# A change to a kernel

A Trainium2 kernel in Tile for eight cores. Each change is traced through the code before it is run; then its result is given, and at the end why.

## The inputs

From the reference program:

~~~python
kernel_name = 'mk_adj_ffn_d1_adj_r2_f22177'
~~~

The reference program's inputs, by name, type and shape, before any split over the cores:

~~~text
x: bfloat16 [2048, 256]
adj: bfloat16 [2048, 2048]
L0_gnn_W_sa: bfloat16 [256, 256]
L0_gnn_a_sa: bfloat16 [1, 512]
L0_gnn_W_gcnb: bfloat16 [256, 256]
L0_gnn_b_gcnb: bfloat16 [256]
L0_gnn_Wa: bfloat16 [1, 512]
L0_gnn_ba: bfloat16 [1]
L0_gnn_Wb: bfloat16 [1, 512]
L0_gnn_bb: bfloat16 [1]
L0_ffn_ln1_g: bfloat16 [256]
L0_ffn_ln1_b: bfloat16 [256]
L0_ffn_ln2_g: bfloat16 [256]
L0_ffn_ln2_b: bfloat16 [256]
L0_ffn_wq: bfloat16 [256, 256]
L0_ffn_bq: bfloat16 [256]
L0_ffn_wk: bfloat16 [256, 256]
L0_ffn_bk: bfloat16 [256]
L0_ffn_wv: bfloat16 [256, 256]
L0_ffn_bv: bfloat16 [256]
L0_ffn_wo: bfloat16 [256, 256]
L0_ffn_bo: bfloat16 [256]
L0_ffn_router_w: bfloat16 [256, 8]
L0_ffn_router_b: bfloat16 [8]
L0_ffn_w1: bfloat16 [8, 256, 1024]
L0_ffn_b1: bfloat16 [8, 1024]
L0_ffn_w2: bfloat16 [8, 1024, 256]
L0_ffn_b2: bfloat16 [8, 256]
~~~

## The kernel

This version passes the check below.

~~~python
import numpy as np
import concourse.bass as bass
import ml_dtypes
from concourse import mybir
F32 = mybir.dt.float32
F16 = mybir.dt.float16
BF = mybir.dt.bfloat16
U32 = mybir.dt.uint32
ALU = mybir.AluOpType
AF = mybir.ActivationFunctionType
AX = mybir.AxisListType
G8 = [list(range(8))]
EPS = 1e-5
CAP = 410.0
def input_shard_spec():
    s8 = ("core_a", "core_b", "hbm")
    return {"x": (s8, None), "adj": (s8, None)}
def kernel(tc, ins, outs):
    nc = tc.nc
    out = outs[0]
    V, S, T, P, Y = nc.vector, nc.scalar, nc.tensor, nc.gpsimd, nc.sync
    I = {k.replace("L0_gnn_", "").replace("L0_ffn_", ""): v for k, v in ins.items()}
    eye = np.eye(128, dtype=np.float32)
    lt_np = np.zeros((8, 8, 128), np.float16)
    for c in range(8):
        lt_np[c, 0:c, :] = 1.0
    ident16_d = nc.inline_tensor(eye.astype(np.float16), name="ident16_c")
    identb_d = nc.inline_tensor(eye.astype(ml_dtypes.bfloat16), name="identb_c")
    tri_d = nc.inline_tensor(np.triu(np.ones((128, 128))).astype(np.float16), name="tri_c")
    lt_d = nc.inline_tensor(lt_np, name="lt_c")
    i2_d = nc.inline_tensor(np.concatenate([np.eye(64), np.eye(64)], 0).astype(np.float32), name="i2_c")
    with tc.sbuf_pool(name="const", bufs=1) as cp, tc.sbuf_pool(name="work", bufs=1) as wp:
        def sb(shape, dt, name, pool=cp):
            return pool.tile(shape, dt, name=name)
        ET = mybir.EngineType
        order_c = tc.manual_schedule(engines={ET.PE, ET.Activation, ET.DVE, ET.Pool, ET.SP})
        order_c.__enter__()
        gpc = tc.sbuf_pool(name="gnn", bufs=1)
        gp = gpc.__enter__()
        row = lambda nm: I[nm].rearrange("(o d) -> o d", o=1)
        xnall = sb([128, 8, 2, 256], F16, "xnall", gp)
        sown = sb([128, 2, 2], F32, "sown")
        sall = sb([128, 8, 2, 2], F32, "sall")
        xs = sb([128, 2, 256], BF, "xs")
        Y.dma_start(out=xs[:], in_=I["x"].rearrange("(t p) d -> p t d", p=128))
        identb = sb([128, 128], BF, "identb")
        S.dma_start(out=identb[:], in_=identb_d[:, :])
        W_sa = sb([128, 2, 256], BF, "W_sa")
        Y.dma_start(out=W_sa[:], in_=I["W_sa"].rearrange("(k p) d -> p k d", p=128))
        asa = sb([2, 256], BF, "asa")
        S.dma_start(out=asa[:], in_=I["a_sa"].rearrange("o (r d) -> (o r) d", r=2))
        ident16 = sb([128, 128], F16, "ident16")
        Y.dma_start(out=ident16[:], in_=ident16_d[:, :])
        adj = sb([128, 2, 2048], BF, "adj", gp)
        for t in range(2):
            Y.dma_start(out=adj[:, t, :], in_=I["adj"][t * 128:(t + 1) * 128, :])
        vecA = sb([4, 256], BF, "vecA")
        for r, nm in enumerate(["Wa", "Wb"]):
            Y.dma_start(out=vecA[2 * r:2 * r + 2, :], in_=I[nm].rearrange("o (r d) -> (o r) d", r=2))
        bab = sb([128, 2], BF, "bab")
        Y.dma_start(out=bab[:, 0:1], in_=row("ba").broadcast_to([128, 1]))
        Y.dma_start(out=bab[:, 1:2], in_=row("bb").broadcast_to([128, 1]))
        W_g = sb([128, 2, 256], BF, "W_g")
        Y.dma_start(out=W_g[:], in_=I["W_gcnb"].rearrange("(k p) d -> p k d", p=128))
        bgz = sb([128, 256], BF, "bgz")
        P.memset(bgz[:], 0.0)
        Y.dma_start(out=bgz[0:1, :], in_=row("b_gcnb"))
        vecB = sb([7, 256], BF, "vecB")
        for r, nm in enumerate(["ln1_g", "ln1_b", "ln2_g", "ln2_b", "bv"]):
            Y.dma_start(out=vecB[r:r + 1, :], in_=row(nm))
        bpr = sb([1, 2, 256], BF, "bpr")
        for m, nm in enumerate(["bq", "bk"]):
            Y.dma_start(out=bpr[:, m, :], in_=row(nm))
        wqkv = sb([128, 3, 2, 256], BF, "wqkv")
        for m, nm in enumerate(["wq", "wk", "wv"]):
            Y.dma_start(out=wqkv[:, m, :, :], in_=I[nm].rearrange("(k p) d -> p k d", p=128))
        wov = sb([128, 2, 256], BF, "wov")
        Y.dma_start(out=wov[:], in_=I["wo"].rearrange("(k p) o -> p k o", p=128))
        boB = sb([128, 256], BF, "boB")
        Y.dma_start(out=boB[:], in_=row("bo").broadcast_to([128, 256]))
        i2 = sb([128, 64], F32, "i2")
        Y.dma_start(out=i2[:], in_=i2_d[:, :])
        nhalf = sb([128, 4], F32, "nhalf")
        P.memset(nhalf[:], -0.5)
        c1 = tc.collective(replica_groups=G8, shared_outs=[sall[:], xnall[:]], sems=3)
        cc = c1.__enter__()
        ones16 = sb([128, 512], F16, "ones16")
        V.memset(ones16[:], 1.0)
        warm = sb([128, 4], F32, "warm")
        S.activation(warm[:], nhalf[:], AF.Exp)
        qk = sb([128, 2, 2048], F16, "qk")
        vaug = sb([128, 16, 64], F16, "vaug")
        def rstd(dst, var, eps, n):
            ve = wp.tile([128, n], F32, name="ve", tag="ve%d" % n, bufs=2)
            V.tensor_scalar(ve[:], var, eps, None, ALU.add)
            P.tensor_tensor(dst, ve[:], nhalf[:, 0:n], ALU.pow)
        def stats1(src, mv, t, name):
            st = wp.tile([128, 6], F32, name=name + "_st", tag="bst", bufs=2)
            V.bn_stats(st[:], src)
            V.bn_aggr(mv[:, t, :], st[:])
        with tc.psum_pool(name="ps1", bufs=1) as pp:
            def warm_pe(n):
                dm = pp.tile([128, 512], F32, name="dm", tag="zp", bufs=1)
                for _ in range(n):
                    T.matmul(dm[:], lhsT=ones16[:, 0:128], rhs=ones16[:], start=True, stop=True)
            warm_pe(7)
            V.memset(vaug[:], 1.0)
            mv0 = sb([128, 2, 2], F32, "mv0")
            for t in range(2):
                stats1(xs[:, t, :], mv0, t, "ln0")
            r0 = sb([128, 2], F32, "r0")
            rstd(r0[:], mv0[:, :, 1], EPS, 2)
            wt = pp.tile([128, 2, 256], BF, name="wt", tag="tp", bufs=2)
            for o in range(2):
                for k in range(2):
                    T.transpose(wt[:, o, k * 128:(k + 1) * 128], W_sa[:, k, o * 128:(o + 1) * 128], identb[:])
            WsT = sb([128, 2, 256], BF, "WsT")
            S.copy(WsT[:], wt[:])
            cola = sb([128, 2, 2], F16, "cola")
            tv = pp.tile([128, 2, 2], BF, name="tv", tag="tp", bufs=2)
            for k in range(2):
                T.transpose(tv[:, k, :], asa[:, k * 128:(k + 1) * 128], identb[0:2, 0:2])
            V.tensor_copy(cola[:], tv[:])
            vps = pp.tile([128, 2, 2], F32, name="vps", tag="misc", bufs=1)
            for k in range(2):
                for o in range(2):
                    T.matmul(vps[:, k, :], lhsT=WsT[:, o, k * 128:(k + 1) * 128], rhs=cola[:, o, 0:2], start=(o == 0), stop=(o == 1))
            xn = sb([128, 2, 256], F16, "xn")
            for t in range(2):
                V.tensor_scalar(xn[:, t, :], xs[:, t, :], mv0[:, t, 0:1], r0[:, t:t + 1], ALU.subtract, ALU.mult)
            xh = sb([128, 2, 256], F32, "xh")
            v1r = sb([128, 2, 128], F16, "v1r")
            v2c = sb([128, 2, 2], F16, "v2c")
            V.tensor_copy(v2c[:], vps[:])
            for k in range(2):
                V.tensor_copy(v1r[:, k, :], vps[:, k, 0:1].broadcast_to([128, 128]))
            xnT = sb([128, 2, 256], F16, "xnT")
            tp = pp.tile([128, 2, 2, 128], F16, name="tpx", tag="tp", bufs=2)
            for t in range(2):
                for k in range(2):
                    T.transpose(tp[:, k, t, :], xn[:, t, k * 128:(k + 1) * 128], ident16[:])
            S.copy(xnT[:], tp[:].rearrange("p k t i -> p k (t i)"))
            srp = pp.tile([128, 2, 2], F32, name="srp", tag="misc", bufs=1)
            for t in range(2):
                for k in range(2):
                    T.matmul(srp[:, t, :], lhsT=xnT[:, k, t * 128:(t + 1) * 128], rhs=v2c[:, k, :], start=(k == 0), stop=(k == 1))
            slb = pp.tile([128, 256], F32, name="slb", tag="slb", bufs=1)
            for k in range(2):
                T.matmul(slb[:], lhsT=v1r[:, k, :], rhs=xnT[:, k, :], start=(k == 0), stop=(k == 1))
            V.tensor_scalar(sown[:, :, 0], srp[:, :, 1], -1.0, None, ALU.mult)
            S.activation(sown[:, :, 1], sown[:, :, 0], AF.Exp, scale=0.01)
            V.tensor_scalar(xh[:], xs[:], 0.5, None, ALU.add)
            epsl = sb([128, 2], F32, "epsl")
            S.activation(epsl[:], srp[:, :, 0], AF.Exp, scale=0.01)
            if True:
                n0 = cc.remote_dma_broadcast_einops(xnall[:, :, 0, :], xn[:, 0, :], remote_sem=cc.sems[0], repeat="R p f -> S p R f")
                n1 = cc.remote_dma_broadcast_einops(xnall[:, :, 1, :], xn[:, 1, :], remote_sem=cc.sems[1], repeat="R p f -> S p R f")
                n2 = cc.remote_dma_broadcast_einops(sall[:].rearrange("p r a b -> p r (a b)"), sown[:].rearrange("p a b -> p (a b)"), remote_sem=cc.sems[2], repeat="R p f -> S p R f")
                cc.wait_inc(cc.sems[0], n0, acquire=[xnall[:, :, 0, :]])
                cc.wait_inc(cc.sems[1], n1, acquire=[xnall[:, :, 1, :]])
                cc.wait_inc(cc.sems[2], n2, acquire=[sall[:]])
            c1.__exit__(None, None, None)
            P.memset(qk[32:64, :, :], 0.0)
            P.memset(qk[64:128, :, :], 0.0)
            P.memset(qk[32:33, 1, :], 1.0)
            c2 = tc.collective(replica_groups=G8, shared_outs=[qk[0:32, :, :], vaug[:, :, 0:32]], sems=3)
            cc = c2.__enter__()
            adjT = sb([128, 16, 256], BF, "adjT", gp)
            msk = sb([128, 16, 256], BF, "msk", gp)
            for g in range(4):
                tpa = pp.tile([128, 4, 256], BF, name="tpa", tag="tp", bufs=2)
                for jj in range(4):
                    for t in range(2):
                        j = g * 4 + jj
                        T.transpose(tpa[:, jj, t * 128:(t + 1) * 128], adj[:, t, j * 128:(j + 1) * 128], identb[:])
                if g < 3:
                    warm_pe(1)
                (V.tensor_copy if g % 2 else S.copy)(adjT[:, g * 4:(g + 1) * 4, :], tpa[:])
            for g in range(4):
                V.tensor_scalar(msk[:, g * 4:(g + 1) * 4, :], adjT[:, g * 4:(g + 1) * 4, :], 0.0, None, ALU.not_equal)
            colsA = sb([128, 2, 4], F16, "colsA")
            tva = pp.tile([128, 2, 4], BF, name="tva", tag="misc", bufs=1)
            for k in range(2):
                T.transpose(tva[:, k, :], vecA[:, k * 128:(k + 1) * 128], identb[0:4, 0:4])
            V.tensor_copy(colsA[:], tva[:])
            order = [2 * r + t for t in range(2) for r in range(8)]
            TT = sb([128, 2, 256], F16, "TT")
            tps = pp.tile([128, 2, 256], F32, name="tps", tag="tps", bufs=1)
            for k in range(2):
                for n, j in enumerate(order):
                    T.matmul(tps[:, k, :], lhsT=xnall[:, j // 2, j % 2, k * 128:(k + 1) * 128], rhs=adjT[:, j, :], start=(n == 0), stop=(n == 15))
            eT = sb([128, 16, 256], BF, "eT", gp)
            UT = sb([128, 2, 256], BF, "UT")
            ups = [pp.tile([128, 256], F32, name="ups%d" % k, tag="ups%d" % k, bufs=1) for k in range(2)]
            sme = [pp.tile([128, 4], F32, name="sme%d" % t, tag="tp", bufs=2) for t in range(2)]
            for j in range(16):
                if j % 2 == 0:
                    ea = gp.tile([128, 2, 256], BF, name="ea", tag="ea", bufs=3)
                S.activation(ea[:, j % 2, :], slb[:], AF.Exp, scale=-0.99, bias=sall[:, j // 2, j % 2, 0:1])
                V.tensor_scalar(ea[:, j % 2, :], ea[:, j % 2, :], sall[:, j // 2, j % 2, 1:2], None, ALU.min)
                if j % 2:
                    V.tensor_tensor(eT[:, j - 1:j + 1, :], ea[:], msk[:, j - 1:j + 1, :], ALU.mult)
                    for i in (j - 1, j):
                        for k in range(2):
                            T.matmul(ups[k][:], lhsT=xnall[:, i // 2, i % 2, k * 128:(k + 1) * 128], rhs=eT[:, i, :], start=(i == 0), stop=(i == 15))
                        for t in range(2):
                            T.matmul(sme[t][:, 0:1], lhsT=eT[:, i, t * 128:(t + 1) * 128], rhs=ones16[:, 0:1], start=(i == 0), stop=(i == 15))
                if j == 11:
                    S.copy(TT[:], tps[:])
                if j == 13:
                    sup = pp.tile([128, 2, 2], F32, name="sup", tag="misc", bufs=1)
                    for t in range(2):
                        for k in range(2):
                            T.matmul(sup[:, t, :], lhsT=TT[:, k, t * 128:(t + 1) * 128], rhs=colsA[:, k, 0:4:2], start=(k == 0), stop=False)
                        for k in range(2):
                            T.matmul(sup[:, t, :], lhsT=xnT[:, k, t * 128:(t + 1) * 128], rhs=colsA[:, k, 1:4:2], start=False, stop=(k == 1))
                    gps = pp.tile([128, 2, 256], F32, name="gps", tag="zp", bufs=1)
                    for t in range(2):
                        T.matmul(gps[:, t, :], lhsT=ones16[:, 0:128], rhs=bgz[:], start=True, stop=False)
                        for k in range(2):
                            T.matmul(gps[:, t, :], lhsT=TT[:, k, t * 128:(t + 1) * 128], rhs=W_g[:, k, :], start=False, stop=(k == 1))
                    gate = sb([128, 2, 2], F32, "gate")
                    gl = sb([128, 2, 2], F32, "gl")
                    V.tensor_tensor(gl[:], sup[:], bab[:].rearrange("p (o c) -> p o c", o=1).broadcast_to([128, 2, 2]), ALU.add)
            S.activation(gate[:], gl[:], AF.Tanh, scale=0.5)
            V.tensor_scalar(gate[:], gate[:], 0.5, 0.5, ALU.mult, ALU.add)
            t0 = sb([128, 2, 256], F32, "t0")
            sums = sb([128, 2], F32, "sums")
            x2 = sb([128, 2, 256], F32, "x2")
            mv1 = sb([128, 2, 2], F32, "mv1")
            rr = sb([128, 2, 2], F32, "rr")
            hn = sb([128, 2, 256], F16, "hn")
            y = sb([128, 2, 256], F32, "y")
            hT = sb([128, 2, 256], F16, "hT")
            bvr = sb([128, 2, 128], BF, "bvr")
            S.activation(t0[:, 0, :], gps[:, 0, :], AF.Copy, scale=gate[:, 0, 1:2])
            S.copy(UT[:, 0, :], ups[0][:])
            V.tensor_copy(UT[:, 1, :], ups[1][:])
            xab = pp.tile([128, 2, 256], F32, name="xab", tag="tps", bufs=1)
            for t in range(2):
                for k in range(2):
                    T.matmul(xab[:, t, :], lhsT=UT[:, k, t * 128:(t + 1) * 128], rhs=W_sa[:, k, :], start=(k == 0), stop=(k == 1))
            cols = sb([128, 2, 5], F32, "cols")
            bperm = sb([128, 2, 2], F32, "bperm")
            tvb = pp.tile([128, 2, 10], BF, name="tvb", tag="tp", bufs=2)
            for k in range(2):
                T.transpose(tvb[:, k, 0:5], vecB[0:5, k * 128:(k + 1) * 128], identb[0:5, 0:5])
            bps = pp.tile([128, 2, 2], F32, name="bps", tag="misc", bufs=1)
            for m in range(2):
                for b in range(2):
                    T.matmul(bps[:, b, m:m + 1], lhsT=bpr[:, m, b:256:2], rhs=ones16[0:1, 0:1], start=True, stop=True)
            for t in range(2):
                V.scalar_tensor_tensor(sums[:, t:t + 1], epsl[:, t:t + 1], 1e-5, sme[t][:, 0:1], ALU.mult, ALU.add)
            V.reciprocal(sums[:], sums[:])
            V.tensor_tensor(gate[:, :, 0], gate[:, :, 0], sums[:], ALU.mult)
            S.activation(t0[:, 1, :], gps[:, 1, :], AF.Copy, scale=gate[:, 1, 1:2])
            t1s, ths = [], []
            for t in range(2):
                t1 = wp.tile([128, 256], F32, name="t1", tag="t1", bufs=2)
                th = wp.tile([128, 256], F32, name="th", tag="th", bufs=2)
                V.scalar_tensor_tensor(t1[:], xab[:, t, :], gate[:, t, 0:1], t0[:, t, :], ALU.mult, ALU.add)
                S.activation(th[:], t1[:], AF.Tanh, scale=0.5)
                ths.append(th)
            V.tensor_copy(cols[:], tvb[:, :, 0:5])
            V.tensor_scalar(cols[:, :, 0], cols[:, :, 0], float((1.0 + EPS) ** -0.5), None, ALU.mult)
            V.tensor_copy(bperm[:], bps[:])
            for t in range(2):
                V.scalar_tensor_tensor(x2[:, t, :], ths[t][:], 0.5, xh[:, t, :], ALU.mult, ALU.add)
                stats1(x2[:, t, :], mv1, t, "ln1")
                rstd(rr[:, t, 0:1], mv1[:, t, 1:2], EPS * EPS / (1.0 + EPS), 1)
            warm_pe(12)
            tph = [pp.tile([128, 2, 128], F16, name="tph%d" % k, tag="tp", bufs=2) for k in range(2)]
            for t in range(2):
                V.tensor_scalar(hn[:, t, :], x2[:, t, :], mv1[:, t, 0:1], rr[:, t, 0:1], ALU.subtract, ALU.mult)
                for k in range(2):
                    T.transpose(tph[k][:, t, :], hn[:, t, k * 128:(k + 1) * 128], ident16[:])
            V.tensor_scalar(hT[:, 0, :], tph[0][:].rearrange("p t i -> p (t i)"), cols[:, 0, 0:1], cols[:, 0, 1:2], ALU.mult, ALU.add)
            S.activation(hT[:, 1, :], tph[1][:].rearrange("p t i -> p (t i)"), AF.Identity, scale=cols[:, 1, 0:1], bias=cols[:, 1, 1:2])
            cbB = sb([128, 256], F32, "cbB")
            qkT = sb([128, 2, 2, 256], F16, "qkT")
            vown = sb([128, 2, 256], F16, "vown")
            if True:
                ns = []
                for i, m in enumerate((1, 0)):
                    for b in range(2):
                        qp = pp.tile([128, 256], F32, name="qp", tag=("zp", "tps", "ups0", "ups1")[2 * i + b], bufs=1)
                        for k in range(2):
                            T.matmul(qp[:], lhsT=wqkv[:, m, k, b:256:2], rhs=hT[:, k, :], start=(k == 0), stop=(k == 1))
                        if b:
                            S.activation(qkT[:, b, m, :], qp[:], AF.Identity, bias=bperm[:, b, m:m + 1])
                        else:
                            V.tensor_scalar(qkT[:, b, m, :], qp[:], bperm[:, b, m:m + 1], None, ALU.add)
                    ns.append(cc.remote_dma_broadcast_einops(qk[0:32, m, :].rearrange("p (r t) -> p r t", r=8), qkT[:, :, m, :], remote_sem=cc.sems[i], rearrange="R (S a) b t -> S (a b) R t"))
                for t in range(2):
                    vp = pp.tile([128, 256], F32, name="vp", tag=("slb", "misc")[t], bufs=1)
                    for k in range(2):
                        T.matmul(vp[:], lhsT=hT[:, k, t * 128:(t + 1) * 128], rhs=wqkv[:, 2, k, :], start=(k == 0), stop=(k == 1))
                    (V.tensor_copy if t else S.copy)(vown[:, t, :], vp[:])
                ns.append(cc.remote_dma_broadcast_einops(vaug[:, :, 0:32].rearrange("p (r t) d -> p r t d", r=8), vown[:], remote_sem=cc.sems[2], rearrange="R p t (S d) -> S p R t d"))
                cc.wait_inc(cc.sems[0], ns[0], acquire=[qk[0:32, 1, :]])
                cc.wait_inc(cc.sems[1], ns[1], acquire=[qk[0:32, 0, :]])
                cc.wait_inc(cc.sems[2], ns[2], acquire=[vaug[:, :, 0:32]])
            c2.__exit__(None, None, None)
            ctxn = sb([128, 16, 32], F16, "ctxn")
            ctxall = sb([128, 2, 8, 32], F16, "ctxall")
            c3 = tc.collective(replica_groups=G8, shared_outs=[ctxall[:]], sems=1)
            cc = c3.__enter__()
            for k in range(2):
                S.activation(bvr[:, k, :], cols[:, k, 4:5].broadcast_to([128, 128]), AF.Copy)
            cbp = pp.tile([128, 256], F32, name="cbp", tag="tp", bufs=2)
            for k in range(2):
                T.matmul(cbp[:], lhsT=bvr[:, k, :], rhs=wov[:, k, :], start=(k == 0), stop=(k == 1))
            rstd(rr[:, :, 1], mv1[:, :, 1], EPS, 2)
            V.tensor_tensor(cbB[:], cbp[:], boB[:], ALU.add)
            for t in range(2):
                V.tensor_scalar(y[:, t, :], x2[:, t, :], mv1[:, t, 0:1], rr[:, t, 1:2], ALU.subtract, ALU.mult)
            warm_pe(4)
        gpc.__exit__(None, None, None)
        wtc = tc.sbuf_pool(name="wts", bufs=1)
        wt_p = wtc.__enter__()
        gate_t = sb([1, 8], F16, "gate_t")
        Y.dma_start(out=gate_t[:], in_=vaug[0:1, 15, 0:8])
        rw = sb([128, 2, 8], BF, "rw")
        Y.dma_start(out=rw[:], in_=I["router_w"].rearrange("(k p) e -> p k e", p=128))
        rbB = sb([128, 8], BF, "rbB")
        Y.dma_start(out=rbB[:], in_=row("router_b").broadcast_to([128, 8]))
        tri16 = sb([128, 128], F16, "tri16")
        Y.dma_start(out=tri16[:], in_=tri_d[:, :])
        pid = nc.sync.partition_id()
        ltm = sb([8, 128], F16, "ltm")
        Y.dma_start(out=ltm[:], in_=lt_d[bass.ds(pid, 1), :, :].rearrange("o r p -> (o r) p"))
        b1r = sb([64, 128], BF, "b1r")
        Y.dma_start(out=b1r[:], in_=I["b1"].rearrange("e (b f) -> (e b) f", f=128))
        b2r = sb([8, 256], BF, "b2r")
        Y.dma_start(out=b2r[:], in_=I["b2"][:, :])
        w1 = sb([128, 8, 2, 1024], BF, "w1", wt_p)
        w2 = sb([128, 8, 8, 256], BF, "w2", wt_p)
        for e in range(8):
            Y.dma_start(out=w1[:, e, :, :], in_=I["w1"][e].rearrange("(k p) f -> p k f", p=128))
            Y.dma_start(out=w2[:, e, :, :], in_=I["w2"][e].rearrange("(b p) d -> p b d", p=128))
        iota8 = sb([128, 8], F32, "iota8")
        P.iota(iota8[:], [[1, 8]], base=0, channel_multiplier=0, allow_small_or_imprecise_dtypes=True)
        iota18 = sb([128, 8], F32, "iota18")
        P.iota(iota18[:], [[1, 8]], base=1, channel_multiplier=0, allow_small_or_imprecise_dtypes=True)
        iota3 = sb([128, 3, 8], F32, "iota3")
        P.iota(iota3[:], [[1, 3], [0, 8]], base=0, channel_multiplier=0, allow_small_or_imprecise_dtypes=True)
        lims = sb([128, 8, 3], F32, "lims")
        P.iota(lims[:], [[0, 8], [64, 3]], base=64, channel_multiplier=0, allow_small_or_imprecise_dtypes=True)
        iotac = sb([128, 6], F32, "iotac")
        P.iota(iotac[:], [[128, 6]], base=0, channel_multiplier=1, allow_small_or_imprecise_dtypes=True)
        iotas = sb([128, 704], F16, "iotas")
        P.iota(iotas[:], [[1, 704]], base=0, channel_multiplier=0, allow_small_or_imprecise_dtypes=True)
        ysb = sb([128, 6, 256], BF, "ysb")
        apc = tc.sbuf_pool(name="att", bufs=1)
        ap = apc.__enter__()
        SC = 1.0 / float(np.sqrt(32.0))
        with tc.psum_pool(name="ps3", bufs=1) as pp:
            units = [(qc, kt) for qc in range(4) for kt in range(16)]
            groups = [units[i:i + 2] for i in range(0, 64, 2)]
            ctxp = {}
            rcall = sb([128, 16, 1], F32, "rcall")
            cm = sb([128, 80], F16, "cm")
            V.memset(cm[:], 0.0)
            def sample(qc):
                smp = pp.tile([128, 4, 128], F32, name="smp", tag="ctx1", bufs=1)
                for q in range(4):
                    for hf in range(2):
                        a = qc * 512 + q * 128 + hf * 64
                        T.matmul(smp[hf * 64:hf * 64 + 64, q, :], lhsT=qk[:, 0, a:a + 64], rhs=qk[:, 1, 0:2048:16], start=True, stop=True)
                V.tensor_reduce(cm[:, 32 + qc * 4:36 + qc * 4], smp[:], AX.X, ALU.max, negate=True)
            def shift(qc):
                crow = pp.tile([128, 512], F32, name="crow", tag="ctx1", bufs=1)
                for q in range(4):
                    T.matmul(crow[0:64, q * 128:(q + 1) * 128], lhsT=cm[:, qc * 4 + q:qc * 4 + q + 64], rhs=ident16[:], start=True, stop=True)
                (V.tensor_copy if qc else S.copy)(qk[32:33, 0, qc * 512:(qc + 1) * 512], crow[32:33, :])
            def pv(grp, pt):
                for u, (qc, kt) in enumerate(grp):
                    if kt == 0:
                        ctxp[qc] = pp.tile([128, 512], F32, name="ctxp", tag="ctx%d" % (qc % 2), bufs=1)
                    hf = (kt % 2) * 64
                    T.matmul(ctxp[qc][hf:hf + 64, :], lhsT=vaug[:, kt, :], rhs=pt[:, u, :], start=(kt < 2), stop=(kt > 13))
                    if kt == 15:
                        cs = ap.tile([128, 512], F32, name="cs", tag="cs", bufs=2)
                        if qc < 3:
                            V.tensor_copy(cs[:], ctxp[qc][:])
                        else:
                            S.copy(cs[:], ctxp[qc][:])
                        late.append(finish(qc, cs))
            def finish(qc, cs):
                tq = pp.tile([128, 4, 64], F32, name="tq", tag="ctx%d" % (qc % 2), bufs=1)
                for q in range(4):
                    for hf in range(2):
                        a = q * 128 + hf * 64
                        T.matmul(tq[hf * 64:hf * 64 + 64, q, :], lhsT=cs[:, a:a + 64], rhs=i2[:], start=True, stop=True)
                    if qc < 3 and q < 3:
                        yield
                rc = rcall[:, qc * 4:qc * 4 + 4, :]
                V.reciprocal(rc, tq[:, :, 32:33])
                V.tensor_tensor(ctxn[:, qc * 4:qc * 4 + 4, :], tq[:, :, 0:32], rc.broadcast_to([128, 4, 32]), ALU.mult)
            late = []
            sample(0)
            shift(0)
            todo = {2: lambda: sample(1), 4: lambda: shift(1), 5: lambda: sample(2), 6: lambda: shift(2), 7: lambda: sample(3), 8: lambda: shift(3), 12: lambda: V.tensor_tensor(y[:], y[:], cbB[:].rearrange("p (o d) -> p o d", o=1).broadcast_to([128, 2, 256]), ALU.add)}
            def attend(todo):
                pend = []
                for gi, grp in enumerate(groups):
                    sp = pp.tile([128, 2, 512], F32, name="sp", tag="sp", bufs=3)
                    for u, (qc, kt) in enumerate(grp):
                        for hf in range(2):
                            T.matmul(sp[hf * 64:(hf + 1) * 64, u, :], lhsT=qk[:, 1, kt * 128 + hf * 64:kt * 128 + hf * 64 + 64], rhs=qk[:, 0, qc * 512:(qc + 1) * 512], start=True, stop=True)
                    pt = ap.tile([128, 2, 512], BF, name="pt", tag="pt", bufs=4)
                    S.activation(pt[:], sp[:], AF.Exp, scale=SC)
                    pend.append((grp, pt))
                    if len(pend) > 2:
                        pv(*pend.pop(0))
                    if late and next(late[0], 1):
                        late.pop(0)
                    if gi in todo:
                        todo[gi]()
                while pend:
                    pv(*pend.pop(0))
                while late:
                    for _ in late.pop(0):
                        pass
            attend(todo)
            okm = sb([128, 16], F16, "okm")
            okf = sb([128, 1], F16, "okf")
            bad = sb([1, 1], mybir.dt.int32, "bad")
            V.tensor_scalar(okm[:], rcall[:].rearrange("p a o -> p (a o)"), 1e-30, None, ALU.is_gt)
            V.tensor_reduce(okf[:], okm[:], AX.X, ALU.min)
            fl = pp.tile([1, 1], F32, name="fl", tag="ctx1", bufs=1)
            T.matmul(fl[:], lhsT=okf[:], rhs=ones16[:, 0:1], start=True, stop=True)
            V.tensor_scalar(bad[:], fl[:], 127.5, None, ALU.is_lt)
            _, (unsafe,) = nc.values_load_multi_w_load_instructions(bad[0:1, 0:1], engines=[ET.PE, ET.Activation, ET.DVE], min_val=0, max_val=1)
            with tc.If(unsafe != 0):
                for ci in range(4):
                    qs = ap.tile([128, 512], F16, name="qs", tag="qs", bufs=1)
                    V.tensor_copy(qs[:], qk[:, 0, ci * 512:(ci + 1) * 512])
                    mx = ap.tile([128, 4, 2], F32, name="mx", tag="mx", bufs=1)
                    for q in range(4):
                        for hf in range(2):
                            sm = pp.tile([128, 2, 512], F32, name="sm", tag="sp", bufs=3)
                            for u in range(2):
                                T.matmul(sm[:, u, :], lhsT=qs[0:32, q * 128:(q + 1) * 128], rhs=qk[0:32, 1, hf * 1024 + u * 512:hf * 1024 + u * 512 + 512], start=True, stop=True)
                            V.tensor_reduce(mx[:, q, hf:hf + 1], sm[:].rearrange("p a b -> p (a b)"), AX.X, ALU.max)
                    V.tensor_reduce(cm[:, 32:36], mx[:], AX.X, ALU.max, negate=True)
                    crow = pp.tile([128, 512], F32, name="crow2", tag="ctx1", bufs=1)
                    for q in range(4):
                        T.matmul(crow[0:64, q * 128:(q + 1) * 128], lhsT=cm[:, q:q + 64], rhs=ident16[:], start=True, stop=True)
                    V.tensor_copy(qs[32:33, :], crow[32:33, :])
                    cx = pp.tile([64, 512], F32, name="cx", tag="ctx0", bufs=1)
                    for g in range(8):
                        sp = pp.tile([128, 2, 512], F32, name="sp2", tag="sp", bufs=3)
                        for u in range(2):
                            kt = 2 * g + u
                            T.matmul(sp[:, u, :], lhsT=qk[:, 1, kt * 128:kt * 128 + 128], rhs=qs[:], start=True, stop=True)
                        pt = ap.tile([128, 2, 512], BF, name="pt2", tag="pt", bufs=4)
                        S.activation(pt[:], sp[:], AF.Exp, scale=SC)
                        for u in range(2):
                            kt = 2 * g + u
                            T.matmul(cx[:], lhsT=vaug[:, kt, :], rhs=pt[:, u, :], start=(kt == 0), stop=(kt == 15))
                    cs = ap.tile([64, 512], F32, name="cs2", tag="cs2", bufs=1)
                    V.tensor_copy(cs[:], cx[:])
                    tq = pp.tile([128, 4, 64], F32, name="tq2", tag="ctx1", bufs=1)
                    for q in range(4):
                        T.matmul(tq[:, q, :], lhsT=cs[:, q * 128:(q + 1) * 128], rhs=i2[0:64, :], start=True, stop=True)
                    rc2 = ap.tile([128, 4, 1], F32, name="rc2", tag="rc2", bufs=1)
                    V.reciprocal(rc2[:], tq[:, :, 32:33])
                    V.tensor_tensor(ctxn[:, ci * 4:ci * 4 + 4, :], tq[:, :, 0:32], rc2[:].broadcast_to([128, 4, 32]), ALU.mult)
        if True:
            n = cc.remote_dma_broadcast_einops(ctxall[:], ctxn[:], remote_sem=cc.sems[0], rearrange="R p (S t) d -> S p t R d")
            cc.wait_inc(cc.sems[0], n, acquire=[ctxall[:]])
        c3.__exit__(None, None, None)
        apc.__exit__(None, None, None)
        z = sb([128, 2, 256], F32, "z")
        base = sb([128, 2, 256], F32, "base")
        h2T = sb([128, 2, 256], F16, "h2T")
        oh16 = sb([128, 2, 8], F16, "oh16")
        b1c = sb([128, 8, 8], F32, "b1c")
        fin = sb([128, 2, 256], BF, "fin")
        finall = sb([128, 8, 2, 256], BF, "finall")
        mv2 = sb([128, 2, 2], F32, "mv2")
        r2 = sb([128, 2], F32, "r2")
        zn = sb([128, 2, 256], F16, "zn")
        cnts = sb([128, 8], F16, "cnts")
        cntall = sb([8, 8], F16, "cntall")
        NW = 11
        NS = NW * 64
        with tc.psum_pool(name="ps4", bufs=1) as pp:
            c4 = tc.collective(replica_groups=G8, shared_outs=[cntall[:]], sems=1)
            cc = c4.__enter__()
            b1p = pp.tile([128, 64], BF, name="b1p", tag="hp", bufs=2)
            T.transpose(b1p[:], b1r[:], identb[0:64, 0:64])
            V.tensor_copy(b1c[:].rearrange("p e f -> p (e f)"), b1p[:])
            ctT = sb([128, 2, 256], F16, "ctT")
            for t in range(2):
                ctp = pp.tile([128, 2, 128], F16, name="ctp", tag="small", bufs=2)
                for k in range(2):
                    T.transpose(ctp[:, k, :], ctxall[:, t, k * 4:(k + 1) * 4, :].rearrange("p r d -> p (r d)"), ident16[:])
                (S.copy if t else V.tensor_copy)(ctT[:, :, t * 128:(t + 1) * 128], ctp[:])
            S.activation(warm[:], nhalf[:], AF.Gelu)
            for t in range(2):
                op = pp.tile([128, 256], F32, name="op", tag="acc%d" % t, bufs=1)
                for k in range(2):
                    T.matmul(op[:], lhsT=ctT[:, k, t * 128:(t + 1) * 128], rhs=wov[:, k, :], start=(k == 0), stop=(k == 1))
                V.tensor_tensor(z[:, t, :], op[:], y[:, t, :], ALU.add)
                stats1(z[:, t, :], mv2, t, "ln2")
                rstd(r2[:, t:t + 1], mv2[:, t, 1:2], EPS, 1)
            for t in range(2):
                V.tensor_scalar(zn[:, t, :], z[:, t, :], mv2[:, t, 0:1], r2[:, t:t + 1], ALU.subtract, ALU.mult)
            tpz = [pp.tile([128, 2, 128], F16, name="tpz%d" % k, tag="small", bufs=2) for k in range(2)]
            for t in range(2):
                for k in range(2):
                    T.transpose(tpz[k][:, t, :], zn[:, t, k * 128:(k + 1) * 128], ident16[:])
            flat = lambda a: a.rearrange("p t i -> p (t i)")
            V.tensor_scalar(h2T[:, 0, :], flat(tpz[0][:]), cols[:, 0, 2:3], cols[:, 0, 3:4], ALU.mult, ALU.add)
            S.activation(h2T[:, 1, :], flat(tpz[1][:]), AF.Identity, scale=cols[:, 1, 2:3], bias=cols[:, 1, 3:4])
            lgp = pp.tile([128, 2, 8], F32, name="lgp", tag="small", bufs=2)
            mask = sb([128, 2, 8], F16, "mask")
            m8 = sb([128, 2, 8], F32, "m8")
            i8 = sb([128, 2, 8], U32, "i8")
            i8f = sb([128, 2, 2], F32, "i8f")
            lg = sb([128, 2, 8], F32, "lg")
            m1 = sb([128, 2, 8], F32, "m1")
            bc = lambda a, n=2: a.rearrange("p (o e) -> p o e", o=1).broadcast_to([128, n, 8])
            for t in range(2):
                for k in range(2):
                    T.matmul(lgp[:, t, :], lhsT=h2T[:, k, t * 128:(t + 1) * 128], rhs=rw[:, k, :], start=(k == 0), stop=(k == 1))
            V.tensor_tensor(lg[:], lgp[:], bc(rbB[:]), ALU.add)
            for t in range(2):
                V.max(m8[:, t, :], lg[:, t, :])
            for t in range(2):
                V.max_index(i8[:, t, :], m8[:, t, :], lg[:, t, :])
            V.tensor_copy(i8f[:], i8[:, :, 0:2])
            V.tensor_tensor(m1[:], bc(iota8[:]), i8f[:, :, 0:1].broadcast_to([128, 2, 8]), ALU.is_equal)
            V.tensor_tensor(m8[:], bc(iota8[:]), i8f[:, :, 1:2].broadcast_to([128, 2, 8]), ALU.is_equal)
            V.tensor_tensor(mask[:], m1[:], m8[:], ALU.add)
            cnt = pp.tile([128, 8], F32, name="cnt", tag="small", bufs=2)
            for t in range(2):
                T.matmul(cnt[:], lhsT=ones16[:, 0:128], rhs=mask[:, t, :], start=(t == 0), stop=(t == 1))
            V.tensor_copy(cnts[:], cnt[:])
            n = cc.remote_dma_broadcast_einops(cntall[:], cnts[0:1, :], remote_sem=cc.sems[0], repeat="R p e -> S (R p) e")
            cc.wait_inc(cc.sems[0], n, acquire=[cntall[:]])
            c4.__exit__(None, None, None)
            c5 = tc.collective(replica_groups=G8, shared_outs=[finall[:]], sems=2)
            cc = c5.__enter__()
            def ranks(nm, m, before=None):
                rk = pp.tile([128, 2, 8], F32, name=nm, tag="small", bufs=2)
                last = before is None
                for t in range(2):
                    if t:
                        T.matmul(rk[:, 1, :], lhsT=ones16[:, 0:128], rhs=m[:, 0, :], start=True, stop=False)
                    T.matmul(rk[:, t, :], lhsT=tri16[:], rhs=m[:, t, :], start=(t == 0), stop=last)
                    if not last:
                        T.matmul(rk[:, t, :], lhsT=before[:], rhs=cntall[:], start=False, stop=True)
                return rk
            mi = sb([128, 2, 8], F32, "mi")
            V.tensor_tensor(mi[:], mask[:], bc(iota18[:]), ALU.mult)
            V.tensor_tensor(base[:], z[:], x2[:], ALU.add)
            V.memset(ysb[64:128, 5, :], 0.0)
            dm = pp.tile([128, 512], F32, name="dm2", tag="yp", bufs=2)
            for _ in range(7):
                T.matmul(dm[:], lhsT=ones16[:, 0:128], rhs=ones16[:], start=True, stop=True)
            rk = ranks("rk", mask, ltm)
            rks = sb([128, 2, 8], F32, "rks")
            amax = sb([128, 2], F32, "amax")
            V.scalar_tensor_tensor(rks[:], rk[:], CAP, mi[:], ALU.is_le, ALU.mult)
            V.tensor_reduce(amax[:], rks[:], AX.X, ALU.max)
            am3 = amax[:].rearrange("p (t o) -> p t o", o=1).broadcast_to([128, 2, 8])
            V.tensor_tensor(oh16[:], bc(iota18[:]), am3, ALU.is_equal)
            lrk = ranks("lrk", oh16)
            num = pp.tile([128, 8], F32, name="num", tag="small", bufs=2)
            for t in range(2):
                T.matmul(num[:], lhsT=ones16[:, 0:128], rhs=oh16[:, t, :], start=(t == 0), stop=(t == 1))
            for _ in range(6):
                T.matmul(dm[:], lhsT=ones16[:, 0:128], rhs=ones16[:], start=True, stop=True)
            kk = sb([128, 8, 3], F32, "kk")
            kov = sb([128, 8], F32, "kov")
            osc = sb([128, 9], F32, "osc")
            oend, obeg = osc[:, 1:9], osc[:, 0:8]
            V.memset(osc[:, 0:1], 0.0)
            V.tensor_tensor(kk[:], num[:].rearrange("p (e o) -> p e o", o=1).broadcast_to([128, 8, 3]), lims[:], ALU.is_gt)
            V.tensor_reduce(kov[:], kk[:], AX.X, ALU.add)
            pr = sb([128, 2, 2, 8], F32, "pr")
            V.tensor_tensor(pr[:, 0, :, :], lrk[:], oh16[:], ALU.mult)
            V.tensor_tensor_scan(oend, kov[:], kov[:], 0.0, ALU.add, ALU.bypass)
            lo = sb([128, 2], F32, "lo")
            V.tensor_scalar(lo[:], amax[:], 64.0, -512.0, ALU.mult, ALU.add)
            V.tensor_tensor(pr[:, 1, :, :], bc(obeg), oh16[:], ALU.mult)
            sel = sb([128, 2, 2], F32, "sel")
            V.tensor_reduce(sel[:], pr[:], AX.X, ALU.add)
            slot = sb([128, 2], F32, "slot")
            pre = sb([128, 2], F32, "pre")
            V.scalar_tensor_tensor(slot[:], sel[:, 1, :], 64.0, lo[:], ALU.mult, ALU.subtract)
            V.scalar_tensor_tensor(pre[:], lo[:], 447.0, sel[:, 0, :], ALU.add, ALU.add)
            V.scalar_tensor_tensor(slot[:], sel[:, 0, :], 64.5, slot[:], ALU.is_gt, ALU.mult)
            V.tensor_tensor(slot[:], slot[:], pre[:], ALU.add)
            perm = sb([128, 2, NS], F16, "perm")
            for c0, c1 in ((0, 256), (256, NS)):
                for t in range(2):
                    V.tensor_scalar(perm[:, t, c0:c1], iotas[:, c0:c1], slot[:, t:t + 1], None, ALU.is_equal)
            ov = sb([128, 3, 8], F32, "ov")
            ov2 = sb([128, 3, 8], F32, "ov2")
            V.tensor_tensor(ov[:], bc(obeg, 3), iota3[:], ALU.is_le)
            V.tensor_tensor(ov2[:], bc(oend, 3), iota3[:], ALU.is_gt)
            V.tensor_tensor(ov[:], ov[:], ov2[:], ALU.mult)
            V.tensor_tensor(ov[:], ov[:], bc(iota8[:], 3), ALU.mult)
            ide = sb([128, 3], F32, "ide")
            V.tensor_reduce(ide[:], ov[:], AX.X, ALU.add)
            idi = sb([128, 3], mybir.dt.int32, "idi")
            V.tensor_copy(idi[:], ide[:])
            h2c = sb([128, 2, NS], F16, "h2c")
            def compact(c0, c1):
                for k in range(2):
                    cps = pp.tile([128, 256], F32, name="cps", tag="yp", bufs=2)
                    for t in range(2):
                        T.matmul(cps[:, 0:c1 - c0], lhsT=zn[:, t, k * 128:(k + 1) * 128], rhs=perm[:, t, c0:c1], start=(t == 0), stop=(t == 1))
                    if k:
                        S.activation(h2c[:, k, c0:c1], cps[:, 0:c1 - c0], AF.Identity, scale=cols[:, k, 2:3], bias=cols[:, k, 3:4])
                    else:
                        V.tensor_scalar(h2c[:, k, c0:c1], cps[:, 0:c1 - c0], cols[:, k, 2:3], cols[:, k, 3:4], ALU.mult, ALU.add)
            wd1 = sb([128, 3, 2, 1024], BF, "wd1", wt_p)
            wd2 = sb([128, 3, 8, 256], BF, "wd2", wt_p)
            bd1 = sb([128, 3, 8], F32, "bd1")
            _, eid = nc.values_load_multi_w_load_instructions(idi[0:1, 0:3], engines=[ET.SP], min_val=0, max_val=7)
            for i in range(3):
                Y.dma_start(out=wd1[:, i, :, :], in_=I["w1"][bass.ds(eid[i], 1), :, :].rearrange("o (k p) f -> p (o k) f", p=128))
                Y.dma_start(out=wd2[:, i, :, :], in_=I["w2"][bass.ds(eid[i], 1), :, :].rearrange("o (b p) d -> p (o b) d", p=128))
            gts = {}
            def hwin(w):
                w1w = w1[:, w, :, :] if w < 8 else wd1[:, w - 8, :, :]
                b1w = b1c[:, w, :] if w < 8 else bd1[:, w - 8, :]
                hp = pp.tile([128, 8, 64], F32, name="hp", tag="hp", bufs=2)
                for fb in range(8):
                    for k in range(2):
                        T.matmul(hp[:, fb, :], lhsT=w1w[:, k, fb * 128:(fb + 1) * 128], rhs=h2c[:, k, w * 64:(w + 1) * 64], start=(k == 0), stop=(k == 1))
                hs = wp.tile([128, 8, 64], F16, name="hs", tag="hs", bufs=3)
                V.tensor_tensor(hs[:], hp[:], b1w.rearrange("p (f o) -> p f o", o=1).broadcast_to([128, 8, 64]), ALU.add)
                gt = wp.tile([128, 8, 64], F16, name="gt", tag="gt", bufs=4)
                S.activation(gt[:], hs[:], AF.Gelu)
                gts[w] = gt
            def ywin(i):
                ws = [w for w in (2 * i, 2 * i + 1) if w < NW]
                yp = pp.tile([128, 256], F32, name="yp", tag="yp", bufs=2)
                for fb in range(8):
                    for w in ws:
                        hf = (w % 2) * 64
                        w2w = w2[:, w, fb, :] if w < 8 else wd2[:, w - 8, fb, :]
                        T.matmul(yp[hf:hf + 64, :], lhsT=gts[w][:, fb, :], rhs=w2w, start=(fb == 0), stop=(fb == 7))
                m = 64 * len(ws)
                S.copy(ysb[0:m, i, :], yp[0:m, :])
            accp = [pp.tile([128, 256], F32, name="accp%d" % t, tag="acc%d" % t, bufs=1) for t in range(2)]
            def unperm(i):
                for t in range(2):
                    T.matmul(accp[t][:], lhsT=permT[:, i, t * 128:(t + 1) * 128], rhs=ysb[:, i, :], start=False, stop=(i == 5))
            compact(0, 256)
            hwin(0)
            hwin(1)
            compact(256, 512)
            dg = sb([128, 2, 128], F16, "dg")
            for t in range(2):
                V.tensor_scalar(dg[:, t, :], ident16[:], slot[:, t:t + 1], None, ALU.mult)
            rowp = pp.tile([128, 256], F32, name="rowp", tag="small", bufs=2)
            T.matmul(rowp[:], lhsT=ones16[:, 0:128], rhs=flat(dg[:]), start=True, stop=True)
            rows = sb([128, 256], F16, "rows")
            V.tensor_copy(rows[:], rowp[:])
            permT = sb([128, 6, 256], F16, "permT")
            hwin(2)
            hwin(3)
            ywin(0)
            ohp = pp.tile([8, 2, 128], F16, name="ohp", tag="small", bufs=2)
            for t in range(2):
                T.transpose(ohp[:, t, :], oh16[:, t, :], ident16[:])
            ohT = sb([8, 2, 128], F16, "ohT")
            V.tensor_copy(ohT[:], ohp[:])
            compact(512, NS)
            hwin(4)
            hwin(5)
            ywin(1)
            for i in range(6):
                V.tensor_scalar(permT[:, i, :], rows[:], iotac[:, i:i + 1], None, ALU.is_equal)
            oi3 = sb([128, 3, 8], F32, "oi3")
            V.tensor_tensor(oi3[:], bc(iota8[:], 3), ide[:].rearrange("p (i o) -> p i o", o=1).broadcast_to([128, 3, 8]), ALU.is_equal)
            bde = sb([128, 3, 8, 8], F32, "bde")
            for i in range(3):
                V.tensor_tensor(bde[:, i, :, :], b1c[:].rearrange("p e f -> p f e"), bc(oi3[:, i, :], 8), ALU.mult)
            V.tensor_reduce(bd1[:], bde[:], AX.X, ALU.add)
            for t in range(2):
                T.matmul(accp[t][:], lhsT=ohT[:, t, :], rhs=b2r[:], start=True, stop=False)
            unperm(0)
            hwin(6)
            hwin(7)
            ywin(2)
            unperm(1)
            hwin(8)
            hwin(9)
            ywin(3)
            unperm(2)
            hwin(10)
            ywin(4)
            unperm(3)
            unperm(4)
            ywin(5)
            unperm(5)
            ns = []
            for t in range(2):
                V.tensor_tensor(fin[:, t, :], accp[t][:], base[:, t, :], ALU.add)
                ns.append(cc.remote_dma_broadcast_einops(finall[:, :, t, :], fin[:, t, :], remote_sem=cc.sems[t], repeat="R p f -> S p R f"))
            for t in range(2):
                cc.wait_inc(cc.sems[t], ns[t], acquire=[finall[:, :, t, :]])
            c5.__exit__(None, None, None)
            outv = out.rearrange("(r t p) d -> p r t d", p=128, t=2)
            Y.dma_start(out=outv[:, :, 0, :], in_=finall[:, :, 0, :])
            Y.dma_start(out=outv[:, :, 1, :], in_=finall[:, :, 1, :])
        wtc.__exit__(None, None, None)
        order_c.__exit__(None, None, None)
~~~

## The check

Each version is built for the chip and then run in the instruction-level simulator with its race detector on. The run must end, and the outputs must be finite and agree with the reference within bounds. A version can fail by a data race, a semaphore race, a deadlock, NaN or inf, wrong values, a read of memory that it has not written, or a refusal by the build. The simulator fills memory that was never written with NaN and refuses most reads of bytes that still belong to an earlier tile. Tile gives a tile its slot at its first write; tiles of one tag take their slots in the order in which the code first writes them, while other ready work may be reordered; a deadlock over slots is found when the kernel is built. The race detector takes semaphore waits and drains, with what follows from them, as order. Queue order serves between TensorE's matmuls and transposes, except in the row-tile case below; on another engine it does not order a compute instruction's write after an earlier compute instruction's read, whatever the distance. It also counts as data races, when nothing orders them, two engines on one PSUM bank and 32-partition quadrant, reads included; two matmuls from different row tiles of one tiling mode into one bank and quadrant; and two Pool instructions in which different Q7 cores both read or both write the same 16 partitions, the cores being counted from each operand's start partition. A wait on an engine's compute instruction covers its earlier compute instructions. Most reads of SBUF or PSUM bytes last written under another tensor's name are refused, padding included.

## Change 1, to the kernel above

~~~diff
--- before.py
+++ after.py
@@ -356,7 +356,7 @@
         SC = 1.0 / float(np.sqrt(32.0))
         with tc.psum_pool(name="ps3", bufs=1) as pp:
             units = [(qc, kt) for qc in range(4) for kt in range(16)]
-            groups = [units[i:i + 2] for i in range(0, 64, 2)]
+            groups = [units[0:1]] + [units[i:i + 3] for i in range(1, 64, 3)]
             ctxp = {}
             rcall = sb([128, 16, 1], F32, "rcall")
             cm = sb([128, 80], F16, "cm")
@@ -400,16 +400,17 @@
             late = []
             sample(0)
             shift(0)
-            todo = {2: lambda: sample(1), 4: lambda: shift(1), 5: lambda: sample(2), 6: lambda: shift(2), 7: lambda: sample(3), 8: lambda: shift(3), 12: lambda: V.tensor_tensor(y[:], y[:], cbB[:].rearrange("p (o d) -> p o d", o=1).broadcast_to([128, 2, 256]), ALU.add)}
+            todo = {1: lambda: sample(1), 2: lambda: shift(1), 3: lambda: sample(2), 4: lambda: shift(2), 5: lambda: sample(3), 6: lambda: shift(3), 10: lambda: V.tensor_tensor(y[:], y[:], cbB[:].rearrange("p (o d) -> p o d", o=1).broadcast_to([128, 2, 256]), ALU.add)}
             def attend(todo):
                 pend = []
                 for gi, grp in enumerate(groups):
-                    sp = pp.tile([128, 2, 512], F32, name="sp", tag="sp", bufs=3)
+                    n = len(grp)
+                    sp = pp.tile([128, 3, 512], F32, name="sp", tag="sp", bufs=2)
                     for u, (qc, kt) in enumerate(grp):
                         for hf in range(2):
                             T.matmul(sp[hf * 64:(hf + 1) * 64, u, :], lhsT=qk[:, 1, kt * 128 + hf * 64:kt * 128 + hf * 64 + 64], rhs=qk[:, 0, qc * 512:(qc + 1) * 512], start=True, stop=True)
-                    pt = ap.tile([128, 2, 512], BF, name="pt", tag="pt", bufs=4)
-                    S.activation(pt[:], sp[:], AF.Exp, scale=SC)
+                    pt = ap.tile([128, 3, 512], BF, name="pt", tag="pt", bufs=5)
+                    S.activation(pt[:, 0:n, :], sp[:, 0:n, :], AF.Exp, scale=SC)
                     pend.append((grp, pt))
                     if len(pend) > 2:
                         pv(*pend.pop(0))
@@ -424,25 +425,23 @@
                         pass
             attend(todo)
             okm = sb([128, 16], F16, "okm")
-            okf = sb([128, 1], F16, "okf")
             bad = sb([1, 1], mybir.dt.int32, "bad")
             V.tensor_scalar(okm[:], rcall[:].rearrange("p a o -> p (a o)"), 1e-30, None, ALU.is_gt)
-            V.tensor_reduce(okf[:], okm[:], AX.X, ALU.min)
-            fl = pp.tile([1, 1], F32, name="fl", tag="ctx1", bufs=1)
-            T.matmul(fl[:], lhsT=okf[:], rhs=ones16[:, 0:1], start=True, stop=True)
-            V.tensor_scalar(bad[:], fl[:], 127.5, None, ALU.is_lt)
-            _, (unsafe,) = nc.values_load_multi_w_load_instructions(bad[0:1, 0:1], engines=[ET.PE, ET.Activation, ET.DVE], min_val=0, max_val=1)
-            with tc.If(unsafe != 0):
-                for ci in range(4):
+            fl = pp.tile([1, 16], F32, name="fl", tag="ctx1", bufs=1)
+            T.matmul(fl[:], lhsT=ones16[:, 0:1], rhs=okm[:], start=True, stop=True)
+            V.tensor_reduce(bad[:], fl[:], AX.X, ALU.min)
+            _, (unsafe,) = nc.values_load_multi_w_load_instructions(bad[0:1, 0:1], engines=[ET.PE, ET.Activation, ET.DVE, ET.Pool, ET.SP], min_val=0, max_val=128)
+            with tc.If(unsafe < 128, preferred_fallthrough_block=False):
+                with tc.For_i(0, 4) as ci:
                     qs = ap.tile([128, 512], F16, name="qs", tag="qs", bufs=1)
-                    V.tensor_copy(qs[:], qk[:, 0, ci * 512:(ci + 1) * 512])
+                    V.tensor_copy(qs[:], qk[:, 0, bass.ds(ci * 512, 512)])
                     mx = ap.tile([128, 4, 2], F32, name="mx", tag="mx", bufs=1)
                     for q in range(4):
                         for hf in range(2):
-                            sm = pp.tile([128, 2, 512], F32, name="sm", tag="sp", bufs=3)
+                            sm = pp.tile([128, 3, 512], F32, name="sm", tag="sp", bufs=2)
                             for u in range(2):
                                 T.matmul(sm[:, u, :], lhsT=qs[0:32, q * 128:(q + 1) * 128], rhs=qk[0:32, 1, hf * 1024 + u * 512:hf * 1024 + u * 512 + 512], start=True, stop=True)
-                            V.tensor_reduce(mx[:, q, hf:hf + 1], sm[:].rearrange("p a b -> p (a b)"), AX.X, ALU.max)
+                            V.tensor_reduce(mx[:, q, hf:hf + 1], sm[:, 0:2, :].rearrange("p a b -> p (a b)"), AX.X, ALU.max)
                     V.tensor_reduce(cm[:, 32:36], mx[:], AX.X, ALU.max, negate=True)
                     crow = pp.tile([128, 512], F32, name="crow2", tag="ctx1", bufs=1)
                     for q in range(4):
@@ -450,12 +449,12 @@
                     V.tensor_copy(qs[32:33, :], crow[32:33, :])
                     cx = pp.tile([64, 512], F32, name="cx", tag="ctx0", bufs=1)
                     for g in range(8):
-                        sp = pp.tile([128, 2, 512], F32, name="sp2", tag="sp", bufs=3)
+                        sp = pp.tile([128, 3, 512], F32, name="sp2", tag="sp", bufs=2)
                         for u in range(2):
                             kt = 2 * g + u
                             T.matmul(sp[:, u, :], lhsT=qk[:, 1, kt * 128:kt * 128 + 128], rhs=qs[:], start=True, stop=True)
-                        pt = ap.tile([128, 2, 512], BF, name="pt2", tag="pt", bufs=4)
-                        S.activation(pt[:], sp[:], AF.Exp, scale=SC)
+                        pt = ap.tile([128, 3, 512], BF, name="pt2", tag="pt", bufs=5)
+                        S.activation(pt[:, 0:2, :], sp[:, 0:2, :], AF.Exp, scale=SC)
                         for u in range(2):
                             kt = 2 * g + u
                             T.matmul(cx[:], lhsT=vaug[:, kt, :], rhs=pt[:, u, :], start=(kt == 0), stop=(kt == 15))
@@ -466,7 +465,7 @@
                         T.matmul(tq[:, q, :], lhsT=cs[:, q * 128:(q + 1) * 128], rhs=i2[0:64, :], start=True, stop=True)
                     rc2 = ap.tile([128, 4, 1], F32, name="rc2", tag="rc2", bufs=1)
                     V.reciprocal(rc2[:], tq[:, :, 32:33])
-                    V.tensor_tensor(ctxn[:, ci * 4:ci * 4 + 4, :], tq[:, :, 0:32], rc2[:].broadcast_to([128, 4, 32]), ALU.mult)
+                    V.tensor_tensor(ctxn[:, bass.ds(ci * 4, 4), :], tq[:, :, 0:32], rc2[:].broadcast_to([128, 4, 32]), ALU.mult)
         if True:
             n = cc.remote_dma_broadcast_einops(ctxall[:], ctxn[:], remote_sem=cc.sems[0], rearrange="R p (S t) d -> S p t R d")
             cc.wait_inc(cc.sems[0], n, acquire=[ctxall[:]])
~~~

### Trace

**Step 1. Hunks in order.**
- `groups`: one unit, then triples. Unit order is unchanged.
- `todo`: keys become 1 to 6 and 10. This moves `sample`, `shift` (tag `ctx1`, `cm`, row 32 of `qk`) and the `y` addition.
- `attend`: `sp` becomes [128, 3, 512] F32 with two buffers; `pt` becomes [128, 3, 512] BF with five; Exp covers `0:n`.
- Safety flag: `okf` disappears, `fl` is [1, 16], and `bad` comes from a minimum reduction.
- Branch: five engines load the flag, the test is `unsafe < 128`, and `For_i(0, 4)` replaces the Python loop, with `bass.ds` slices of `qk` and `ctxn`.
- Fallback tiles on `sp` and `pt` take the new shapes; their reads are cut to `0:2`.

**Step 2. Do the groups cover every unit?** Group 0 is unit 0. Group g from 1 on is units 3g−2 to 3g, so group 1 is 1, 2, 3, group 11 is 31, 32, 33 and group 21 is 61, 62, 63. That makes 22 groups and 64 units. Group 0 writes only `sp[:, 0, :]`; `pt[:, 0:n, :], sp[:, 0:n, :]` with n = 1 reads no unwritten plane. `pv` then reads `pt[:, u, :]` for u below n only.

**Step 3. PSUM space and banks.** One `sp` tile is 3·512·4 = 6144 bytes per partition, exactly three banks. Two make six; `ctx0` and `ctx1` bring the total to eight, the whole memory. Each matmul writes one plane of 512 fp32, which is one bank. The Exp of a triple streams 1536 elements, below the 4K PSUM free limit for ScalarE that the Trainium skill gives under ScalarE: Activation LUTs. Two live tiles share no bank, so Exp on one slot and matmuls on the other stay apart. Reuse of a slot at gi waits for the Exp of gi−2, since the tile's release depends on its accessors.

**Step 4. Is SBUF still large enough?** `pt` goes from 4·2 KiB to 5·3 KiB, seven KiB more. The weights pool is 64 KiB for `w1`, `w2` plus 24 KiB for `wd1`, `wd2`. The attention pool is near 22 KiB, the work pool near 11 KiB, and the constants sum roughly to 70 KiB. About 191 KiB against about 208 KiB leaves more than the close-margin distance.

**Step 5. Are the shifts in place before their scores?** `shift(1)` runs at gi 2; unit 16, the first of qc 1, sits in group 6. `shift(2)` runs at gi 4; unit 32 sits in group 11. `shift(3)` runs at gi 6; unit 48 sits in group 16. Each shift writes `qk[32:33, 0, qc * 512:(qc + 1) * 512]` before those columns are scored, after `sample(qc)` has read them with row 32 still zero. The `sample`/`shift` pairs alternate on `ctx1`, each pair released by its VectorE read.

**Step 6. Can `ctx1` or `ctx0` be wanted while still held?** `pv` of group g runs at gi = g+2.
- `ctxp[1]` starts with unit 16, group 6, at gi 8. `shift(3)` at gi 6 was the last other `ctx1` user.
- `finish(0)` follows unit 15 in group 5, at gi 7. The generator yields after q = 0, 1, 2, so it runs at gi 7, 8, 9 and ends at 10. `ctxp[2]` starts with unit 32 at gi 13 on `ctx0`.
- Group 11 is a mixed group: unit 31 closes qc 1 and unit 32 opens qc 2. The `cs` copy comes first, then `ctxp[2]` takes `ctx0`, already free. `finish(1)` takes `ctx1` over gi 13 to 16.
- Group 16 at gi 18: unit 47 closes qc 2 and unit 48 opens `ctxp[3]` on `ctx1`, free since gi 16. `finish(2)` takes `ctx0` over gi 18 to 21.
- After the loop, groups 20 and 21 drain; unit 63 closes qc 3 and `finish(3)` uses `ctx1` after its copy.

No tile's first write in code order precedes the last use of its slot's holder, so no slot cycle forms. At most three `pt` tiles are pending against five slots, and two `cs` slots serve one unfinished generator at a time.

**Step 7. Accumulation flags.** `start=(kt < 2), stop=(kt > 13)` depends on kt alone. kt 0 opens partitions 0–63 and kt 1 opens 64–127, in different quadrants. In group 11, unit 32 with kt 0 opens in `ctx0`, leaving `ctx1` untouched. All these contractions use 128 rows, so row tiles do not arise.

**Step 8. The `y` addition at gi 10.** `y` and `cbB` were finished before the pool opened, and `base`, `z` read later. Placement affects time alone.

**Step 9. Is the new flag right?** `fl` is ones[128, 1] transposed times `okm` [128, 16], giving [1, 16], all written. Each column counts good partitions, so 128 when all pass. The minimum over 16 is 128 exactly when every entry is good, and integers to 128 are exact in fp32. `V.tensor_reduce(bad[:], fl[:], AX.X, ALU.min)` reads one PSUM input and writes int32 to SBUF; a minimum accumulates nothing, so a low-precision sum check has no evident subject. `max_val=128` matches the range. `unsafe < 128` is true exactly in the bad case. `okf` has no remaining reader.

**Step 10. Five engines and the loop.** Could an engine meet the back edge without the others? The loop's back edge is an all-engine barrier; PE, Activation, DVE, Pool and SP all load the flag, so all five enter or all skip. SP has its weight DMAs queued before the load, and none of those depends on the branch. The outstanding collective starts its broadcast only after the block. How the builder treats `preferred_fallthrough_block` or an omitted step is not in the printed lines.

**Step 11. The loop body.** ci = 0 gives columns 0–511, ci = 3 gives 1536–2047; `ctxn` rows 0–3 up to 12–15, all in bounds. The dynamic operands are on VectorE in SBUF along the free dimension. `sm[:, 0:2, :]` is two contiguous planes, both written by u = 0, 1. `cm[:, q:q + 64]` puts column 32+q in row 32, the only row read. `sp2` and `pt2` read planes 0 and 1 only. With ordinary data the counts are 128 and the body is skipped.

**Step 12. Weighing.** No fault was found. The tightest new accesses are the mixed groups 11 and 16; the `ctx0` and `ctx1` hand-overs close through the generators ending at gi 10 and gi 16, before gi 13 and gi 18. The partial tile of group 0 closes with `sp[:, 0:n, :]`. The remaining risk is the builder's handling of a dynamic loop inside a conditional under the manual schedule, which would show as a build refusal or hang. The forecast is a pass.

Verdict before the run: it passes the check (chance of passing: 78 in 100).

### Result

The version passed the check.

## Why change 1 passed

A near version deadlocked:

~~~text
concourse.bass_interp.DeadlockException: Deadlock detected!
Tile crow_830 (needed by I-831, InstMatmult from kernel.py::374) is waiting for a slot of tag 'ctx1' of pool 'ps3' (bufs=1); all of that tag's slots are held by ctxp_824.
If the tiles on a line above must be live at the same time, raise bufs= for their tag or give some of them another tag.
Core 0, ins I-832, InstMatmult from kernel.py::374 deadlocked waiting for instruction I-831, InstMatmult from kernel.py::374 to start in instruction I-832
Core 0, ins I-833, InstMatmult from kernel.py::374 deadlocked waiting for instruction I-831, InstMatmult from kernel.py::374 to start in instruction I-833
[cut]
~~~

From that version to this one:

~~~diff
--- before.py
+++ after.py
@@ -401,5 +401,5 @@
             sample(0)
             shift(0)
-            todo = {2: lambda: sample(1), 4: lambda: shift(1), 5: lambda: sample(2), 6: lambda: shift(2), 7: lambda: sample(3), 8: lambda: shift(3), 12: lambda: V.tensor_tensor(y[:], y[:], cbB[:].rearrange("p (o d) -> p o d", o=1).broadcast_to([128, 2, 256]), ALU.add)}
+            todo = {1: lambda: sample(1), 2: lambda: shift(1), 3: lambda: sample(2), 4: lambda: shift(2), 5: lambda: sample(3), 6: lambda: shift(3), 10: lambda: V.tensor_tensor(y[:], y[:], cbB[:].rearrange("p (o d) -> p o d", o=1).broadcast_to([128, 2, 256]), ALU.add)}
             def attend(todo):
                 pend = []
~~~

The place most easily broken is the single `ctx1` slot (`bufs=1`), shared in `attend` by `smp`, `crow` and, for odd `qc`, `ctxp` and `tq`. With triples, unit 16, the first of qc 1, lies in group 6. Since `if len(pend) > 2` delays `pv` by two, `ctxp[1]` takes `ctx1` at gi 8. It holds it until unit 31, in group 11, at gi 13.

The new `todo` puts `shift(3)` at 6, so every `sample` and `shift` is through with `ctx1` before gi 8.

The near version kept `8: lambda: shift(3)`. In one iteration `pv` runs before `todo[gi]()`, so `ctxp[1]` is written first. `crow` then needs the slot, while the remaining matmuls that would finish `ctxp[1]` come later in TensorE's fixed order. That matches "Tile crow_830 ... all of that tag's slots are held by ctxp_824"; that these are `shift(3)` and `ctxp[1]` follows from the code, as the message gives no qc.

With the earlier pairs, unit 16 lay in group 8 and `pv` reached it at gi 10, after `shift(3)` at 8. The deciding rule, slots given at first write in code order, comes from the check's text; the message shows only who waits and who holds the slot.

On a chip. No chip run of this version is shown, and a pass in the simulator leaves that open.

The trace in hindsight. Step 6 decided it: "`ctxp[1]` starts with unit 16, group 6, at gi 8. `shift(3)` at gi 6 was the last other `ctx1` user." Recounted, this holds, as do the `finish` spans 7 to 10, 13 to 16 and 18 to 21.

Step 5 has one false phrase: "each pair released by its VectorE read". `shift(0)` is read out by ScalarE, `(V.tensor_copy if qc else S.copy)`; the slot hand-over is unaffected. Step 4's "the constants sum roughly to 70 KiB" is low: the printed shapes of that pool sum to nearly 80 KiB, so the total is about 200 KiB rather than 191, still under about 208. Step 8 wrongly names `base` as a later reader: only `z` reads `y`, and `base` adds `z` and `x2`.

Step 10 left `preferred_fallthrough_block` open, and step 12 the dynamic loop inside the conditional. The pass settles that the build accepts them. Whether the fallback body computes correctly was likely not tested, since ordinary data should skip it.

To carry over. When work is regrouped under a delayed consumer, recompute at which iteration each accumulator first takes a single-slot tag, and check that every step scheduled by iteration number on that tag comes before it or after the accumulator's last read, counting the order inside the iteration.
